# A change to a kernel

A Trainium2 kernel in raw Bass. Each change is traced through the code before it is run; then its result is given, and at the end why.

## The inputs

From the reference program:

~~~python
kernel_name = 'mk_adj_resnorm_d1_adj_r2_044b35'
_drawn_inputs = setup_inputs
def setup_inputs(seed: int=0):
    np.random.seed(seed)
    _w = jnp.asarray
    def _rec_inputs():
        import jax
        import jax.numpy as jnp
        _gk = jax.random.key(seed)
        x = -0.0005207 + 1.001 * jax.random.normal(jax.random.fold_in(_gk, 1), (4096, 128), jnp.float32)
        _a = jax.random.bernoulli(jax.random.fold_in(_gk, 2), 0.00390625, (4096, 4096))
        adj = _a.astype(jnp.int32)
        return (x, adj)
    x, adj = _rec_inputs()
    def _L0_gnn_setup():
        import jax, jax.numpy as jnp
        import numpy as np
        N = 4096
        IN_F = 128
        OUT_F = 128
        ALPHA = 0.2
        NEG_INF = -1000000000000.0
        def _xavier(key, shape, gain=1.414):
            fan_in, fan_out = (shape[0], shape[1])
            bound = gain * np.sqrt(6.0 / (fan_in + fan_out))
            return jax.random.uniform(key, shape, jnp.float32, -bound, bound)
        key = jax.random.key(seed)
        k1, k2, k3, k4 = jax.random.split(key, 4)
        inp = jax.random.normal(k1, (N, IN_F), jnp.float32)
        adj = jax.random.randint(k2, (N, N), 0, 2, jnp.int32)
        W = _xavier(k3, (IN_F, OUT_F))
        a = _xavier(k4, (2 * OUT_F, 1))
        return {'inp': inp, 'adj': adj, 'W': W, 'a': a}
    _L0_gnn_all = _L0_gnn_setup()
    _L0_gnn_in = {k: v for k, v in _L0_gnn_all.items() if k in ('W', 'a')}
    del _L0_gnn_all
    return {'x': x, 'adj': adj, 'L0_gnn_W': _L0_gnn_in['W'], 'L0_gnn_a': _L0_gnn_in['a']}
def setup_inputs(seed=0):
    import zlib
    import numpy as np
    out = dict(_drawn_inputs(seed))
    spreads = {}
    factors = {}
    for name, (base, spread) in spreads.items():
        noise = np.random.default_rng([zlib.crc32(name.encode()), seed]).standard_normal(out[name].shape)
        drawn = base * np.exp(spread * noise) if base else spread * noise
        out[name] = jnp.asarray(drawn.astype(out[name].dtype))
    for name, factor in factors.items():
        out[name] = (out[name] * factor).astype(out[name].dtype)
    return out
~~~

## The kernel

This version passes the check below.

~~~python
from contextlib import ExitStack
import numpy as np
import concourse.bass as bass
from concourse import mybir
F32 = mybir.dt.float32
BF16 = mybir.dt.bfloat16
I32 = mybir.dt.int32
ALU = mybir.AluOpType
ACT = mybir.ActivationFunctionType
AX = mybir.AxisListType
P = 128
N = 4096
TILES = 8
ROWS = TILES * P
CHUNKS = N // ROWS
STEPS = N // P
PAIR = 2
UNITS = STEPS // PAIR
ADJ_RING = 4
BODY = ADJ_RING
TURNS = UNITS // BODY
MASK_RING = 2
P_RING = 4
YW = P + 1
YS = 132
BANK = 512
SLOT = 256
ALPHA = 0.2
LIFT = 60.0
CUT = float(np.exp(np.float64(LIFT + 1.0)))
STEEP = 1.0e6
EPS = 1e-5
def gat_layer(nc, x_rows, x_cols, w_rows, w_cols, a_cols, identity, adj, out):
    with ExitStack() as ctx:
        def sb(name, shape, dt=F32):
            return ctx.enter_context(nc.sbuf_tensor(name, shape, dt))
        def sem(name):
            return ctx.enter_context(nc.semaphore(name))
        xT = sb("xT", [P, N])
        w_ext = sb("w_ext", [P, YW])
        wT = sb("wT", [P, P])
        a_sb = sb("a_sb", [P, 2])
        ident = sb("ident", [P, P])
        ones_row = sb("ones_row", [1, P])
        ones_sq = sb("ones_sq", [P, P])
        wa = sb("wa", [P, 2])
        wa1_wide = sb("wa1_wide", [P, P])
        x_sum = sb("x_sum", [P, 1])
        x_sum_wide = sb("x_sum_wide", [P, P])
        s2 = sb("s2", [P, STEPS])
        part_max = sb("part_max", [P, 1])
        top_one = sb("top_one", [1, 1])
        q_bias = sb("q_bias", [P, 1])
        f_bias = sb("f_bias", [P, 1])
        q = sb("q", [P, STEPS])
        f = sb("f", [P, STEPS])
        r = sb("r", [P, N])
        h_sum = sb("h_sum", [P, P])
        y = sb("y", [P, STEPS * YS])
        adj_ring = sb("adj_ring", [P, ADJ_RING, PAIR, ROWS], I32)
        mask_ring = sb("mask_ring", [P, MASK_RING, PAIR, ROWS], BF16)
        p_ring = sb("p_ring", [P, P_RING, ROWS])
        x_sb = sb("x_sb", [P, 2, ROWS])
        empty = sb("empty", [P, TILES])
        total = sb("total", [P, TILES])
        scale = sb("scale", [P, TILES])
        num = sb("num", [P, ROWS])
        exp_h = sb("exp_h", [P, ROWS])
        relu_h = sb("relu_h", [P, ROWS])
        elu_h = sb("elu_h", [P, ROWS])
        resid = sb("resid", [P, ROWS])
        stats = sb("stats", [P, TILES, 6])
        moments = sb("moments", [P, TILES, 2])
        eps_col = sb("eps_col", [P, 1])
        sigm_bias = sb("sigm_bias", [P, 1])
        std = sb("std", [P, TILES])
        rstd = sb("rstd", [P, TILES])
        res = sb("res", [P, 2, ROWS])
        ps = ctx.enter_context(nc.psum_tensor("ps", [P, 8 * BANK], F32))
        def acc(chunk):
            half = (chunk % 2) * 4 * BANK
            return ps[:, half:half + 4 * BANK].rearrange("p (n c) -> p n c", c=SLOT)
        y3 = y[:, :].rearrange("p (t c) -> p t c", c=YS)
        SPARE = 4 * BANK + YW + 3
        wa_ps = ps[:, SPARE:SPARE + 2]
        s2_ps = ps[:, SPARE + SLOT:SPARE + SLOT + STEPS]
        max_ps = ps[0:1, 0:P]
        top_ps = ps[:, BANK:BANK + 1]
        hsum_ps = ps[:, 2 * BANK:2 * BANK + P]
        w_landed = sem("w_landed")
        xT_landed = [sem(f"xT_landed{c}") for c in range(CHUNKS)]
        adj_landed = [sem(f"adj_landed{s}") for s in range(ADJ_RING)]
        x_landed = [sem("x_landed0"), sem("x_landed1")]
        stored = [sem("stored0"), sem("stored1")]
        consts_set = sem("consts_set")
        wa_summed = sem("wa_summed")
        wa_copied = sem("wa_copied")
        wa_spread = sem("wa_spread")
        xsum_done = sem("xsum_done")
        xsum_spread = sem("xsum_spread")
        s2_summed = sem("s2_summed")
        s2_copied = sem("s2_copied")
        part_max_done = sem("part_max_done")
        max_turned = sem("max_turned")
        top_found = sem("top_found")
        top_spread = sem("top_spread")
        bias_ready = sem("bias_ready")
        qf_ready = sem("qf_ready")
        s1_summed = sem("s1_summed")
        r_raw = sem("r_raw")
        r_ready = sem("r_ready")
        hsum_summed = sem("hsum_summed")
        hsum_copied = sem("hsum_copied")
        h_summed = sem("h_summed")
        y_ready = sem("y_ready")
        mask_ready = sem("mask_ready")
        p_ready = sem("p_ready")
        p_used = sem("p_used")
        empty_found = sem("empty_found")
        total_done = sem("total_done")
        scale_ready = sem("scale_ready")
        num_ready = sem("num_ready")
        exp_ready = sem("exp_ready")
        relu_ready = sem("relu_ready")
        elu_ready = sem("elu_ready")
        resid_ready = sem("resid_ready")
        stats_ready = sem("stats_ready")
        moments_ready = sem("moments_ready")
        std_ready = sem("std_ready")
        rstd_ready = sem("rstd_ready")
        res_ready = sem("res_ready")
        block = ctx.enter_context(nc.Block())
        @block.sync
        def _(sp):
            sp.dma_start(wT[:], w_cols).then_inc(w_landed, 16)
            sp.dma_start(a_sb[:], a_cols).then_inc(w_landed, 16)
            sp.dma_start(w_ext[:, 0:P], w_rows).then_inc(w_landed, 16)
            sp.dma_start(ident[:], identity).then_inc(w_landed, 16)
            for c in range(CHUNKS):
                sp.dma_start(xT[:, c * ROWS:(c + 1) * ROWS], x_cols[:, c * ROWS:(c + 1) * ROWS]).then_inc(xT_landed[c], 16)
            for s in range(ADJ_RING):
                sp.dma_start(adj_ring[:, s], adj[s]).then_inc(adj_landed[s], 16)
            with sp.Fori(1, CHUNKS * TURNS) as turn:
                for s in range(BODY):
                    sp.wait_ge(mask_ready, turn * BODY + (s - ADJ_RING + 1))
                    sp.dma_start(adj_ring[:, s], adj[bass.ds(turn * BODY + s, 1)].rearrange("u p k i -> p (u k) i")
                                 ).then_inc(adj_landed[s], 16)
        @block.gpsimd
        def _(pool):
            for c in range(2):
                pool.dma_start(x_sb[:, c], x_rows[c]).then_inc(x_landed[c], 16)
            for c in range(CHUNKS):
                pool.wait_ge(elu_ready, c + 1)
                pool.wait_ge(x_landed[c % 2], 16 * (c // 2 + 1))
                if c >= 1:
                    pool.wait_ge(res_ready, c)
                nc.gpsimd.tensor_tensor(resid[:], elu_h[:], x_sb[:, c % 2], ALU.add).then_inc(resid_ready, 1)
                if c + 2 < CHUNKS:
                    pool.wait_ge(resid_ready, c + 1)
                    pool.dma_start(x_sb[:, c % 2], x_rows[c + 2]).then_inc(x_landed[c % 2], 16)
                pool.wait_ge(res_ready, c + 1)
                pool.dma_start(out[c], res[:, c % 2]).then_inc(stored[c % 2], 16)
            for s in range(2):
                pool.wait_ge(stored[s], 16 * (CHUNKS // 2))
        @block.scalar
        def _(act):
            act.wait_ge(consts_set, 1)
            act.wait_ge(s2_copied, 1)
            act.wait_ge(bias_ready, 2)
            nc.scalar.activation(q[:], s2[:], ACT.Exp, bias=q_bias[:], scale=1.0 - ALPHA).then_inc(qf_ready, 1)
            nc.scalar.activation(f[:], s2[:], ACT.Exp, bias=f_bias[:], scale=ALPHA).then_inc(qf_ready, 1)
            for c in range(CHUNKS):
                act.wait_ge(s1_summed, c + 1)
                nc.scalar.activation(r[:, c * ROWS:(c + 1) * ROWS], ps[:, (c % 2) * 2 * BANK:(c % 2 + 1) * 2 * BANK], ACT.Exp,
                                     bias=q_bias[:], scale=-(1.0 - ALPHA)).then_inc(r_raw, 1)
            def mask(unit, s, landed):
                act.wait_ge(adj_landed[s], landed)
                nc.scalar.activation(mask_ring[:, s % MASK_RING], adj_ring[:, s], ACT.Sigmoid,
                                     bias=sigm_bias[:], scale=STEEP).then_inc(mask_ready, 1)
            def elu_parts(c):
                act.wait_ge(scale_ready, c + 1)
                act.wait_ge(num_ready, c + 1)
                if c >= 1:
                    act.wait_ge(elu_ready, c)
                for n in range(TILES):
                    cols = slice(n * P, (n + 1) * P)
                    e = nc.scalar.activation(exp_h[:, cols], num[:, cols], ACT.Exp, scale=scale[:, n:n + 1])
                e.then_inc(exp_ready, 1)
                for n in range(TILES):
                    cols = slice(n * P, (n + 1) * P)
                    e = nc.scalar.activation(relu_h[:, cols], num[:, cols], ACT.Relu, scale=scale[:, n:n + 1])
                e.then_inc(relu_ready, 1)
            def deviation(c):
                act.wait_ge(moments_ready, c + 1)
                nc.scalar.activation(std[:], moments[:, :, 1], ACT.Sqrt, bias=eps_col[:]).then_inc(std_ready, 1)
            for c in range(CHUNKS):
                for s in range(BODY):
                    unit = c * UNITS + s
                    if unit >= MASK_RING:
                        act.wait_ge(p_ready, PAIR * (unit - MASK_RING + 1))
                    mask(unit, s, 16 * (c * TURNS + 1))
                    if c >= 1 and s == 0:
                        elu_parts(c - 1)
                    if c >= 1 and s == 2:
                        deviation(c - 1)
                with act.Fori(c * TURNS + 1, (c + 1) * TURNS) as turn:
                    for s in range(BODY):
                        act.wait_ge(p_ready, turn * (PAIR * BODY) + PAIR * (s - MASK_RING + 1))
                        mask(None, s, turn * 16 + 16)
            elu_parts(CHUNKS - 1)
            deviation(CHUNKS - 1)
        @block.vector
        def _(dve):
            nc.vector.memset(ones_row[:], 1.0)
            nc.vector.memset(ones_sq[:], 1.0)
            nc.vector.memset(sigm_bias[:], -0.5 * STEEP)
            nc.vector.memset(eps_col[:], EPS).then_inc(consts_set, 1)
            dve.wait_ge(wa_summed, 1)
            nc.vector.tensor_copy(wa[:], wa_ps).then_inc(wa_copied, 1)
            dve.wait_ge(wa_copied, 1)
            dve.wait_ge(consts_set, 1)
            nc.vector.tensor_scalar(wa1_wide[:], ones_sq[:], wa[:, 0:1], None, ALU.mult).then_inc(wa_spread, 1)
            dve.wait_ge(w_landed, 64)
            nc.vector.tensor_copy(w_ext[:, P:YW], wa[:, 1:2]).then_inc(wa_spread, 1)
            for c in range(CHUNKS):
                dve.wait_ge(xT_landed[c], 16)
            nc.vector.reduce_sum(x_sum[:], xT[:], AX.X).then_inc(xsum_done, 1)
            dve.wait_ge(xsum_done, 1)
            nc.vector.tensor_scalar(x_sum_wide[:], ones_sq[:], x_sum[:, 0:1], None, ALU.mult).then_inc(xsum_spread, 1)
            dve.wait_ge(s2_summed, 1)
            nc.vector.reduce_max(part_max[:], s2_ps, AX.X).then_inc(part_max_done, 1)
            nc.vector.tensor_copy(s2[:], s2_ps).then_inc(s2_copied, 1)
            dve.wait_ge(max_turned, 1)
            nc.vector.reduce_max(top_one[:], max_ps, AX.X).then_inc(top_found, 1)
            dve.wait_ge(top_spread, 1)
            nc.vector.tensor_scalar(q_bias[:], top_ps, -(1.0 - ALPHA), LIFT, ALU.mult, ALU.add).then_inc(bias_ready, 1)
            nc.vector.tensor_scalar(f_bias[:], top_ps, -ALPHA, None, ALU.mult).then_inc(bias_ready, 1)
            dve.wait_ge(hsum_summed, 1)
            nc.vector.tensor_copy(h_sum[:], hsum_ps).then_inc(hsum_copied, 1)
            def cut_r(c):
                cols = r[:, c * ROWS:(c + 1) * ROWS]
                dve.wait_ge(r_raw, c + 1)
                nc.vector.tensor_scalar(cols, cols, CUT, None, ALU.min).then_inc(r_ready, 1)
            def make_y(c):
                t = slice(c * TILES, (c + 1) * TILES)
                dve.wait_ge(h_summed, c + 1)
                dve.wait_ge(qf_ready, 2)
                nc.vector.tensor_tensor(y3[:, t, 0:P], acc(1)[:, :, 0:P],
                                        f[:, t].unsqueeze(2).broadcast_to([P, TILES, P]), ALU.mult).then_inc(y_ready, 1)
                nc.vector.tensor_copy(y3[:, t, P], f[:, t]).then_inc(y_ready, 1)
            cut_r(0)
            make_y(0)
            def weigh(rows, k, q_col):
                slot = k % P_RING
                m = mask_ring[:, (k // PAIR) % MASK_RING, k % PAIR]
                nc.vector.scalar_tensor_tensor(p_ring[:, slot], rows, q_col, m, ALU.max, ALU.mult).then_inc(p_ready, 1)
            def totals(c):
                a = acc(c)
                dve.wait_ge(p_used, (c + 1) * STEPS)
                nc.vector.tensor_scalar(empty[:], a[:, :, P], 0.0, None, ALU.is_equal).then_inc(empty_found, 1)
                dve.wait_ge(empty_found, c + 1)
                nc.vector.scalar_tensor_tensor(total[:], empty[:], float(N), a[:, :, P], ALU.mult, ALU.add).then_inc(total_done, 1)
                dve.wait_ge(total_done, c + 1)
                nc.vector.reciprocal(scale[:], total[:]).then_inc(scale_ready, 1)
                dve.wait_ge(hsum_copied, 1)
                if c >= 1:
                    dve.wait_ge(relu_ready, c)
                for n in range(TILES):
                    u = nc.vector.scalar_tensor_tensor(num[:, n * P:(n + 1) * P], h_sum[:], empty[:, n:n + 1], a[:, n, 0:P],
                                                       ALU.mult, ALU.add)
                u.then_inc(num_ready, 1)
            def elu(c):
                dve.wait_ge(exp_ready, c + 1)
                dve.wait_ge(relu_ready, c + 1)
                if c >= 1:
                    dve.wait_ge(resid_ready, c)
                nc.vector.scalar_tensor_tensor(elu_h[:], exp_h[:], 1.0, relu_h[:], ALU.min, ALU.add).then_inc(elu_ready, 1)
            def row_moments(c):
                dve.wait_ge(resid_ready, c + 1)
                for n in range(TILES):
                    u = nc.vector.bn_stats(stats[:, n], resid[:, n * P:(n + 1) * P])
                u.then_inc(stats_ready, 1)
                dve.wait_ge(stats_ready, c + 1)
                for n in range(TILES):
                    u = nc.vector.bn_aggr(moments[:, n], stats[:, n])
                u.then_inc(moments_ready, 1)
            def normalise(c):
                dve.wait_ge(std_ready, c + 1)
                nc.vector.reciprocal(rstd[:], std[:]).then_inc(rstd_ready, 1)
                dve.wait_ge(rstd_ready, c + 1)
                if c >= 2:
                    dve.wait_ge(stored[c % 2], 16 * (c // 2))
                for n in range(TILES):
                    cols = slice(n * P, (n + 1) * P)
                    u = nc.vector.tensor_scalar(res[:, c % 2, cols], resid[:, cols], moments[:, n, 0:1], rstd[:, n:n + 1],
                                                ALU.subtract, ALU.mult)
                u.then_inc(res_ready, 1)
            for c in range(CHUNKS):
                rows = r[:, c * ROWS:(c + 1) * ROWS]
                dve.wait_ge(r_ready, c + 1)
                for k in range(PAIR * BODY):
                    step = c * STEPS + k
                    if k % PAIR == 0:
                        dve.wait_ge(mask_ready, step // PAIR + 1)
                    if step >= P_RING:
                        dve.wait_ge(p_used, step - P_RING + 1)
                    weigh(rows, k, q[:, k:k + 1])
                    if c == 0 and k in (1, 3, 5):
                        make_y((k + 1) // 2)
                        cut_r((k + 1) // 2)
                    if c >= 1 and k == 0:
                        totals(c - 1)
                    if c >= 1 and k == 3:
                        elu(c - 1)
                    if c >= 1 and k == 4:
                        row_moments(c - 1)
                    if c >= 1 and k == 7:
                        normalise(c - 1)
                with dve.Fori(1, TURNS) as turn:
                    for k in range(PAIR * BODY):
                        if k % PAIR == 0:
                            dve.wait_ge(mask_ready, turn * BODY + (c * UNITS + k // PAIR + 1))
                        dve.wait_ge(p_used, turn * (PAIR * BODY) + (c * STEPS + k - P_RING + 1))
                        weigh(rows, k, q[:, bass.ds(turn * (PAIR * BODY) + k, 1)])
            c = CHUNKS - 1
            totals(c)
            elu(c)
            row_moments(c)
            normalise(c)
        @block.tensor
        def _(pe):
            pe.wait_ge(w_landed, 64)
            nc.tensor.matmul(wa_ps, wT[:], a_sb[:], start=True, stop=True).then_inc(wa_summed, 1)
            pe.wait_ge(wa_copied, 1)
            for t in range(STEPS):
                if t % TILES == 0:
                    pe.wait_ge(xT_landed[t // TILES], 16)
                m = nc.tensor.matmul(s2_ps[:, t:t + 1], xT[:, t * P:(t + 1) * P], wa[:, 1:2], start=True, stop=True)
            m.then_inc(s2_summed, 1)
            pe.wait_ge(part_max_done, 1)
            nc.tensor.transpose(max_ps, part_max[:], ident[:]).then_inc(max_turned, 1)
            pe.wait_ge(xsum_spread, 1)
            nc.tensor.matmul(hsum_ps, x_sum_wide[:], w_ext[:, 0:P], start=True, stop=True).then_inc(hsum_summed, 1)
            pe.wait_ge(top_found, 1)
            nc.tensor.matmul(top_ps, ones_row[:], top_one[:], start=True, stop=True).then_inc(top_spread, 1)
            pe.wait_ge(wa_spread, 2)
            def s1_rows(c):
                for half in range(2):
                    cols = slice(c * ROWS + half * BANK, c * ROWS + (half + 1) * BANK)
                    bank = (c % 2) * 2 + half
                    m = nc.tensor.matmul(ps[:, bank * BANK:(bank + 1) * BANK], wa1_wide[:], xT[:, cols], start=True, stop=True)
                m.then_inc(s1_summed, 1)
            def h_tiles(c):
                for n in range(TILES):
                    t = c * TILES + n
                    m = nc.tensor.matmul(acc(1)[:, n, 0:P], xT[:, t * P:(t + 1) * P], w_ext[:, 0:P], start=True, stop=True)
                m.then_inc(h_summed, 1)
            pe.wait_ge(bias_ready, 2)
            pe.wait_ge(s2_copied, 1)
            s1_rows(0)
            h_tiles(0)
            pe.wait_ge(hsum_copied, 1)
            s1_rows(1)
            for c in (2, 3):
                pe.wait_ge(r_raw, c - 1)
                s1_rows(c)
            pe.wait_ge(r_raw, CHUNKS)
            def add_up(c, k, y_tile, first):
                for n in range(TILES):
                    m = nc.tensor.matmul(acc(c)[:, n, 0:YW], p_ring[:, k % P_RING, n * P:(n + 1) * P], y_tile,
                                         start=(first and n % 2 == 0), stop=True, skip_group_check=True)
                m.then_inc(p_used, 1)
            for c in range(CHUNKS):
                if c >= 2:
                    pe.wait_ge(num_ready, c - 1)
                for k in range(PAIR * BODY):
                    if c == 0 and k == 0:
                        pe.wait_ge(y_ready, 2)
                    pe.wait_ge(p_ready, c * STEPS + k + 1)
                    add_up(c, k, y3[:, k, 0:YW], k == 0)
                    if c == 0 and k in (0, 2, 4):
                        pe.wait_ge(y_ready, k + 2)
                        h_tiles(k // 2 + 1)
                if c == 0:
                    pe.wait_ge(y_ready, 2 * CHUNKS)
                with pe.Fori(1, TURNS) as turn:
                    for k in range(PAIR * BODY):
                        pe.wait_ge(p_ready, turn * (PAIR * BODY) + (c * STEPS + k + 1))
                        add_up(c, k, y[:, bass.ds(turn * (PAIR * BODY * YS) + k * YS, YW)], False)
def kernel(x, adj, L0_gnn_W, L0_gnn_a):
    import concourse.bacc as bacc
    from concourse.bass_utils import run_bass_kernel_spmd
    x, adj, W, a = (np.asarray(v) for v in (x, adj, L0_gnn_W, L0_gnn_a))
    v = adj.reshape(CHUNKS, P, TILES, CHUNKS, P, TILES // PAIR, PAIR)
    v = np.ascontiguousarray(v.transpose(0, 3, 5, 4, 6, 2, 1)).reshape(CHUNKS * UNITS, P, PAIR, ROWS)
    arrays = {
        "x_rows": x.reshape(CHUNKS, P, ROWS),
        "x_cols": np.ascontiguousarray(x.reshape(CHUNKS, P, TILES, P).transpose(3, 0, 2, 1)).reshape(P, N),
        "w_rows": W,
        "w_cols": np.ascontiguousarray(W.T),
        "a_cols": np.ascontiguousarray(a.reshape(2, P).T),
        "identity": np.eye(P, dtype=np.float32),
        "adj": v,
    }
    nc = bacc.Bacc("TRN2", target_bir_lowering=False, num_devices=1)
    aps = [nc.dram_tensor(n, list(v.shape), mybir.dt.from_np(v.dtype), kind="ExternalInput").ap() for n, v in arrays.items()]
    out = nc.dram_tensor("out", [CHUNKS, P, ROWS], F32, kind="ExternalOutput").ap()
    gat_layer(nc, *aps, out)
    result = run_bass_kernel_spmd(nc, [arrays], core_ids=[0])
    return result.results[0]["out"].reshape(N, P)
~~~

## The check

Each version is built for the chip and then run in the instruction-level simulator with its race detector on. The run must end, and the outputs must be finite and agree with the reference within bounds. A version can fail by a data race, a semaphore race, a deadlock, NaN or inf, wrong values, a read of memory that it has not written, or a refusal by the build. The simulator fills memory that was never written with NaN and refuses most reads of bytes that still belong to an earlier tile.

## Change 1, to the kernel above

~~~diff
--- before.py
+++ after.py
@@ -19,8 +19,12 @@
 ADJ_RING = 4
 BODY = ADJ_RING
 TURNS = UNITS // BODY
-MASK_RING = 2
-P_RING = 4
+MASK_RING = BODY
+P_RING = PAIR * BODY
+GROUP = 2
+GROUPS = TILES // GROUP
+GROUPED = 4
+TOTALS_AT = 7
 YW = P + 1
 YS = 132
 BANK = 512
@@ -37,7 +41,7 @@
         def sem(name):
             return ctx.enter_context(nc.semaphore(name))
         xT = sb("xT", [P, N])
-        w_ext = sb("w_ext", [P, YW])
+        w_sb = sb("w_sb", [P, P])
         wT = sb("wT", [P, P])
         a_sb = sb("a_sb", [P, 2])
         ident = sb("ident", [P, P])
@@ -45,9 +49,9 @@
         ones_sq = sb("ones_sq", [P, P])
         wa = sb("wa", [P, 2])
         wa1_wide = sb("wa1_wide", [P, P])
-        x_sum = sb("x_sum", [P, 1])
+        halves = sb("halves", [P, N // 2])
+        table_junk = sb("table_junk", [P, 1])
         x_sum_wide = sb("x_sum_wide", [P, P])
-        s2 = sb("s2", [P, STEPS])
         part_max = sb("part_max", [P, 1])
         top_one = sb("top_one", [1, 1])
         q_bias = sb("q_bias", [P, 1])
@@ -80,26 +84,28 @@
         def acc(chunk):
             half = (chunk % 2) * 4 * BANK
             return ps[:, half:half + 4 * BANK].rearrange("p (n c) -> p n c", c=SLOT)
+        def s1_ps(chunk):
+            bank = 4 + 2 * (chunk % 2)
+            return ps[:, bank * BANK:(bank + 2) * BANK]
         y3 = y[:, :].rearrange("p (t c) -> p t c", c=YS)
-        SPARE = 4 * BANK + YW + 3
-        wa_ps = ps[:, SPARE:SPARE + 2]
-        s2_ps = ps[:, SPARE + SLOT:SPARE + SLOT + STEPS]
-        max_ps = ps[0:1, 0:P]
-        top_ps = ps[:, BANK:BANK + 1]
-        hsum_ps = ps[:, 2 * BANK:2 * BANK + P]
+        wa_ps = acc(0)[:, 0, P:P + 2]
+        s2_ps = acc(0)[:, 1, P:P + STEPS]
+        top_ps = acc(0)[:, 2, P:P + 1]
+        max_ps = acc(0)[0:1, 3, P:2 * P]
+        hsum_ps = acc(1)[:, 0, P:2 * P]
         w_landed = sem("w_landed")
         xT_landed = [sem(f"xT_landed{c}") for c in range(CHUNKS)]
         adj_landed = [sem(f"adj_landed{s}") for s in range(ADJ_RING)]
         x_landed = [sem("x_landed0"), sem("x_landed1")]
         stored = [sem("stored0"), sem("stored1")]
+        last_stored = sem("last_stored")
         consts_set = sem("consts_set")
         wa_summed = sem("wa_summed")
         wa_copied = sem("wa_copied")
-        wa_spread = sem("wa_spread")
+        wa1_spread = sem("wa1_spread")
         xsum_done = sem("xsum_done")
         xsum_spread = sem("xsum_spread")
         s2_summed = sem("s2_summed")
-        s2_copied = sem("s2_copied")
         part_max_done = sem("part_max_done")
         max_turned = sem("max_turned")
         top_found = sem("top_found")
@@ -113,9 +119,11 @@
         hsum_copied = sem("hsum_copied")
         h_summed = sem("h_summed")
         y_ready = sem("y_ready")
+        first_mask = sem("first_mask")
         mask_ready = sem("mask_ready")
         p_ready = sem("p_ready")
         p_used = sem("p_used")
+        last_sums = sem("last_sums")
         empty_found = sem("empty_found")
         total_done = sem("total_done")
         scale_ready = sem("scale_ready")
@@ -124,18 +132,16 @@
         relu_ready = sem("relu_ready")
         elu_ready = sem("elu_ready")
         resid_ready = sem("resid_ready")
+        last_resid = sem("last_resid")
         stats_ready = sem("stats_ready")
         moments_ready = sem("moments_ready")
         std_ready = sem("std_ready")
         rstd_ready = sem("rstd_ready")
         res_ready = sem("res_ready")
+        last_res_ready = sem("last_res_ready")
         block = ctx.enter_context(nc.Block())
         @block.sync
         def _(sp):
-            sp.dma_start(wT[:], w_cols).then_inc(w_landed, 16)
-            sp.dma_start(a_sb[:], a_cols).then_inc(w_landed, 16)
-            sp.dma_start(w_ext[:, 0:P], w_rows).then_inc(w_landed, 16)
-            sp.dma_start(ident[:], identity).then_inc(w_landed, 16)
             for c in range(CHUNKS):
                 sp.dma_start(xT[:, c * ROWS:(c + 1) * ROWS], x_cols[:, c * ROWS:(c + 1) * ROWS]).then_inc(xT_landed[c], 16)
             for s in range(ADJ_RING):
@@ -145,11 +151,30 @@
                     sp.wait_ge(mask_ready, turn * BODY + (s - ADJ_RING + 1))
                     sp.dma_start(adj_ring[:, s], adj[bass.ds(turn * BODY + s, 1)].rearrange("u p k i -> p (u k) i")
                                  ).then_inc(adj_landed[s], 16)
+            for half in range(2):
+                cols = slice(half * ROWS // 2, (half + 1) * ROWS // 2)
+                sp.wait_ge(last_res_ready, half + 1)
+                sp.dma_start(out[CHUNKS - 1][:, cols], res[:, (CHUNKS - 1) % 2, cols]).then_inc(last_stored, 16)
+            sp.wait_ge(last_stored, 32)
         @block.gpsimd
         def _(pool):
             for c in range(2):
                 pool.dma_start(x_sb[:, c], x_rows[c]).then_inc(x_landed[c], 16)
             for c in range(CHUNKS):
+                pool.wait_ge(xT_landed[c], 16)
+            width = N // 2
+            nc.gpsimd.tensor_tensor(halves[:, 0:width], xT[:, 0:width], xT[:, width:N], ALU.add).then_inc(xsum_done, 1)
+            folds = 1
+            while width > 1:
+                width //= 2
+                pool.wait_ge(xsum_done, folds)
+                nc.gpsimd.tensor_tensor(halves[:, 0:width], halves[:, 0:width], halves[:, width:2 * width], ALU.add
+                                        ).then_inc(xsum_done, 1)
+                folds += 1
+            pool.wait_ge(xsum_done, folds)
+            pool.wait_ge(consts_set, 1)
+            nc.gpsimd.tensor_scalar(x_sum_wide[:], ones_sq[:], halves[:, 0:1], None, ALU.mult).then_inc(xsum_spread, 1)
+            for c in range(CHUNKS - 1):
                 pool.wait_ge(elu_ready, c + 1)
                 pool.wait_ge(x_landed[c % 2], 16 * (c // 2 + 1))
                 if c >= 1:
@@ -160,55 +185,70 @@
                     pool.dma_start(x_sb[:, c % 2], x_rows[c + 2]).then_inc(x_landed[c % 2], 16)
                 pool.wait_ge(res_ready, c + 1)
                 pool.dma_start(out[c], res[:, c % 2]).then_inc(stored[c % 2], 16)
-            for s in range(2):
-                pool.wait_ge(stored[s], 16 * (CHUNKS // 2))
+            pool.wait_ge(stored[0], 32)
+            pool.wait_ge(stored[1], 16)
         @block.scalar
         def _(act):
+            act.dma_start(wT[:], w_cols).then_inc(w_landed, 16)
+            act.dma_start(a_sb[:], a_cols).then_inc(w_landed, 16)
+            act.dma_start(w_sb[:, 0:P], w_rows).then_inc(w_landed, 16)
+            act.dma_start(ident[:], identity).then_inc(w_landed, 16)
             act.wait_ge(consts_set, 1)
-            act.wait_ge(s2_copied, 1)
+            nc.scalar.activation(table_junk[:], eps_col[:], ACT.Exp)
             act.wait_ge(bias_ready, 2)
-            nc.scalar.activation(q[:], s2[:], ACT.Exp, bias=q_bias[:], scale=1.0 - ALPHA).then_inc(qf_ready, 1)
-            nc.scalar.activation(f[:], s2[:], ACT.Exp, bias=f_bias[:], scale=ALPHA).then_inc(qf_ready, 1)
-            for c in range(CHUNKS):
+            nc.scalar.activation(q[:], s2_ps, ACT.Exp, bias=q_bias[:], scale=1.0 - ALPHA).then_inc(qf_ready, 1)
+            nc.scalar.activation(f[:], s2_ps, ACT.Exp, bias=f_bias[:], scale=ALPHA).then_inc(qf_ready, 1)
+            def make_r(c):
                 act.wait_ge(s1_summed, c + 1)
-                nc.scalar.activation(r[:, c * ROWS:(c + 1) * ROWS], ps[:, (c % 2) * 2 * BANK:(c % 2 + 1) * 2 * BANK], ACT.Exp,
+                nc.scalar.activation(r[:, c * ROWS:(c + 1) * ROWS], s1_ps(c), ACT.Exp,
                                      bias=q_bias[:], scale=-(1.0 - ALPHA)).then_inc(r_raw, 1)
-            def mask(unit, s, landed):
+            make_r(0)
+            make_r(1)
+            def mask(s, landed, count=1):
                 act.wait_ge(adj_landed[s], landed)
-                nc.scalar.activation(mask_ring[:, s % MASK_RING], adj_ring[:, s], ACT.Sigmoid,
-                                     bias=sigm_bias[:], scale=STEEP).then_inc(mask_ready, 1)
-            def elu_parts(c):
-                act.wait_ge(scale_ready, c + 1)
-                act.wait_ge(num_ready, c + 1)
-                if c >= 1:
-                    act.wait_ge(elu_ready, c)
-                for n in range(TILES):
+                nc.scalar.activation(mask_ring[:, s], adj_ring[:, s], ACT.Sigmoid,
+                                     bias=sigm_bias[:], scale=STEEP).then_inc(mask_ready, count)
+            def elu_parts(g, before, tiles):
+                act.wait_ge(scale_ready, g + 1)
+                act.wait_ge(num_ready, g + 1)
+                if before:
+                    act.wait_ge(elu_ready, before)
+                for n in tiles:
                     cols = slice(n * P, (n + 1) * P)
                     e = nc.scalar.activation(exp_h[:, cols], num[:, cols], ACT.Exp, scale=scale[:, n:n + 1])
                 e.then_inc(exp_ready, 1)
-                for n in range(TILES):
+                for n in tiles:
                     cols = slice(n * P, (n + 1) * P)
                     e = nc.scalar.activation(relu_h[:, cols], num[:, cols], ACT.Relu, scale=scale[:, n:n + 1])
                 e.then_inc(relu_ready, 1)
-            def deviation(c):
-                act.wait_ge(moments_ready, c + 1)
+            def deviation(c, groups):
+                act.wait_ge(moments_ready, groups)
                 nc.scalar.activation(std[:], moments[:, :, 1], ACT.Sqrt, bias=eps_col[:]).then_inc(std_ready, 1)
             for c in range(CHUNKS):
                 for s in range(BODY):
                     unit = c * UNITS + s
+                    if unit == 0:
+                        act.wait_ge(first_mask, 1)
+                        continue
                     if unit >= MASK_RING:
                         act.wait_ge(p_ready, PAIR * (unit - MASK_RING + 1))
-                    mask(unit, s, 16 * (c * TURNS + 1))
-                    if c >= 1 and s == 0:
-                        elu_parts(c - 1)
+                    mask(s, 16 * (c * TURNS + 1), 2 if unit == 1 else 1)
                     if c >= 1 and s == 2:
-                        deviation(c - 1)
+                        elu_parts(c - 1, c - 1, range(TILES))
+                    if c >= 1 and s == 3:
+                        deviation(c - 1, c)
                 with act.Fori(c * TURNS + 1, (c + 1) * TURNS) as turn:
                     for s in range(BODY):
                         act.wait_ge(p_ready, turn * (PAIR * BODY) + PAIR * (s - MASK_RING + 1))
-                        mask(None, s, turn * 16 + 16)
-            elu_parts(CHUNKS - 1)
-            deviation(CHUNKS - 1)
+                        mask(s, turn * 16 + 16)
+                if c == 0:
+                    make_r(2)
+                    make_r(3)
+            nc.scalar.activation(table_junk[:], eps_col[:], ACT.Exp)
+            for g in range(GROUPS):
+                elu_parts(CHUNKS - 1 + g, CHUNKS - 1, range(g * GROUP, (g + 1) * GROUP))
+            nc.scalar.activation(table_junk[:], eps_col[:], ACT.Sqrt)
+            deviation(CHUNKS - 1, CHUNKS - 1 + GROUPS)
         @block.vector
         def _(dve):
             nc.vector.memset(ones_row[:], 1.0)
@@ -219,24 +259,16 @@
             nc.vector.tensor_copy(wa[:], wa_ps).then_inc(wa_copied, 1)
             dve.wait_ge(wa_copied, 1)
             dve.wait_ge(consts_set, 1)
-            nc.vector.tensor_scalar(wa1_wide[:], ones_sq[:], wa[:, 0:1], None, ALU.mult).then_inc(wa_spread, 1)
-            dve.wait_ge(w_landed, 64)
-            nc.vector.tensor_copy(w_ext[:, P:YW], wa[:, 1:2]).then_inc(wa_spread, 1)
-            for c in range(CHUNKS):
-                dve.wait_ge(xT_landed[c], 16)
-            nc.vector.reduce_sum(x_sum[:], xT[:], AX.X).then_inc(xsum_done, 1)
-            dve.wait_ge(xsum_done, 1)
-            nc.vector.tensor_scalar(x_sum_wide[:], ones_sq[:], x_sum[:, 0:1], None, ALU.mult).then_inc(xsum_spread, 1)
+            nc.vector.tensor_scalar(wa1_wide[:], ones_sq[:], wa[:, 0:1], None, ALU.mult).then_inc(wa1_spread, 1)
             dve.wait_ge(s2_summed, 1)
             nc.vector.reduce_max(part_max[:], s2_ps, AX.X).then_inc(part_max_done, 1)
-            nc.vector.tensor_copy(s2[:], s2_ps).then_inc(s2_copied, 1)
             dve.wait_ge(max_turned, 1)
             nc.vector.reduce_max(top_one[:], max_ps, AX.X).then_inc(top_found, 1)
             dve.wait_ge(top_spread, 1)
             nc.vector.tensor_scalar(q_bias[:], top_ps, -(1.0 - ALPHA), LIFT, ALU.mult, ALU.add).then_inc(bias_ready, 1)
             nc.vector.tensor_scalar(f_bias[:], top_ps, -ALPHA, None, ALU.mult).then_inc(bias_ready, 1)
-            dve.wait_ge(hsum_summed, 1)
-            nc.vector.tensor_copy(h_sum[:], hsum_ps).then_inc(hsum_copied, 1)
+            dve.wait_ge(adj_landed[0], 16)
+            nc.vector.tensor_scalar(mask_ring[:, 0], adj_ring[:, 0], 0.0, None, ALU.is_gt).then_inc(first_mask, 1)
             def cut_r(c):
                 cols = r[:, c * ROWS:(c + 1) * ROWS]
                 dve.wait_ge(r_raw, c + 1)
@@ -245,88 +277,123 @@
                 t = slice(c * TILES, (c + 1) * TILES)
                 dve.wait_ge(h_summed, c + 1)
                 dve.wait_ge(qf_ready, 2)
-                nc.vector.tensor_tensor(y3[:, t, 0:P], acc(1)[:, :, 0:P],
+                nc.vector.tensor_tensor(y3[:, t, 0:P], acc(min(c, 1))[:, :, 0:P],
                                         f[:, t].unsqueeze(2).broadcast_to([P, TILES, P]), ALU.mult).then_inc(y_ready, 1)
                 nc.vector.tensor_copy(y3[:, t, P], f[:, t]).then_inc(y_ready, 1)
+            make_y(0)
             cut_r(0)
-            make_y(0)
             def weigh(rows, k, q_col):
-                slot = k % P_RING
                 m = mask_ring[:, (k // PAIR) % MASK_RING, k % PAIR]
-                nc.vector.scalar_tensor_tensor(p_ring[:, slot], rows, q_col, m, ALU.max, ALU.mult).then_inc(p_ready, 1)
-            def totals(c):
+                nc.vector.scalar_tensor_tensor(p_ring[:, k % P_RING], rows, q_col, m, ALU.max, ALU.mult).then_inc(p_ready, 1)
+            def totals(c, g, before, tiles):
                 a = acc(c)
-                dve.wait_ge(p_used, (c + 1) * STEPS)
-                nc.vector.tensor_scalar(empty[:], a[:, :, P], 0.0, None, ALU.is_equal).then_inc(empty_found, 1)
-                dve.wait_ge(empty_found, c + 1)
-                nc.vector.scalar_tensor_tensor(total[:], empty[:], float(N), a[:, :, P], ALU.mult, ALU.add).then_inc(total_done, 1)
-                dve.wait_ge(total_done, c + 1)
-                nc.vector.reciprocal(scale[:], total[:]).then_inc(scale_ready, 1)
+                t = slice(tiles[0], tiles[-1] + 1)
+                nc.vector.tensor_scalar(empty[:, t], a[:, t, P], 0.0, None, ALU.is_equal).then_inc(empty_found, 1)
+                dve.wait_ge(empty_found, g + 1)
+                nc.vector.scalar_tensor_tensor(total[:, t], empty[:, t], float(N), a[:, t, P], ALU.mult, ALU.add
+                                               ).then_inc(total_done, 1)
+                dve.wait_ge(total_done, g + 1)
+                nc.vector.reciprocal(scale[:, t], total[:, t]).then_inc(scale_ready, 1)
                 dve.wait_ge(hsum_copied, 1)
-                if c >= 1:
-                    dve.wait_ge(relu_ready, c)
-                for n in range(TILES):
+                if before:
+                    dve.wait_ge(relu_ready, before)
+                for n in tiles:
                     u = nc.vector.scalar_tensor_tensor(num[:, n * P:(n + 1) * P], h_sum[:], empty[:, n:n + 1], a[:, n, 0:P],
                                                        ALU.mult, ALU.add)
                 u.then_inc(num_ready, 1)
-            def elu(c):
-                dve.wait_ge(exp_ready, c + 1)
-                dve.wait_ge(relu_ready, c + 1)
-                if c >= 1:
-                    dve.wait_ge(resid_ready, c)
-                nc.vector.scalar_tensor_tensor(elu_h[:], exp_h[:], 1.0, relu_h[:], ALU.min, ALU.add).then_inc(elu_ready, 1)
-            def row_moments(c):
-                dve.wait_ge(resid_ready, c + 1)
-                for n in range(TILES):
+            def elu(g, before, tiles):
+                cols = slice(tiles[0] * P, (tiles[-1] + 1) * P)
+                dve.wait_ge(exp_ready, g + 1)
+                dve.wait_ge(relu_ready, g + 1)
+                if before:
+                    dve.wait_ge(resid_ready, before)
+                nc.vector.scalar_tensor_tensor(elu_h[:, cols], exp_h[:, cols], 1.0, relu_h[:, cols], ALU.min, ALU.add
+                                               ).then_inc(elu_ready, 1)
+            def row_moments(g, tiles):
+                for n in tiles:
                     u = nc.vector.bn_stats(stats[:, n], resid[:, n * P:(n + 1) * P])
                 u.then_inc(stats_ready, 1)
-                dve.wait_ge(stats_ready, c + 1)
-                for n in range(TILES):
+                dve.wait_ge(stats_ready, g + 1)
+                for n in tiles:
                     u = nc.vector.bn_aggr(moments[:, n], stats[:, n])
                 u.then_inc(moments_ready, 1)
-            def normalise(c):
+            def inverse_deviation(c):
                 dve.wait_ge(std_ready, c + 1)
                 nc.vector.reciprocal(rstd[:], std[:]).then_inc(rstd_ready, 1)
                 dve.wait_ge(rstd_ready, c + 1)
-                if c >= 2:
-                    dve.wait_ge(stored[c % 2], 16 * (c // 2))
-                for n in range(TILES):
+            def normalise(c, tiles):
+                for n in tiles:
                     cols = slice(n * P, (n + 1) * P)
                     u = nc.vector.tensor_scalar(res[:, c % 2, cols], resid[:, cols], moments[:, n, 0:1], rstd[:, n:n + 1],
                                                 ALU.subtract, ALU.mult)
-                u.then_inc(res_ready, 1)
+                return u
             for c in range(CHUNKS):
                 rows = r[:, c * ROWS:(c + 1) * ROWS]
                 dve.wait_ge(r_ready, c + 1)
                 for k in range(PAIR * BODY):
                     step = c * STEPS + k
-                    if k % PAIR == 0:
+                    if step == 0:
+                        dve.wait_ge(first_mask, 1)
+                    elif step % PAIR == 0:
                         dve.wait_ge(mask_ready, step // PAIR + 1)
                     if step >= P_RING:
                         dve.wait_ge(p_used, step - P_RING + 1)
                     weigh(rows, k, q[:, k:k + 1])
-                    if c == 0 and k in (1, 3, 5):
-                        make_y((k + 1) // 2)
-                        cut_r((k + 1) // 2)
-                    if c >= 1 and k == 0:
-                        totals(c - 1)
-                    if c >= 1 and k == 3:
-                        elu(c - 1)
-                    if c >= 1 and k == 4:
-                        row_moments(c - 1)
-                    if c >= 1 and k == 7:
-                        normalise(c - 1)
-                with dve.Fori(1, TURNS) as turn:
+                    if c == 0 and k in (2, 5, 7):
+                        make_y((k + 1) // 3 + (k == 7))
+                    if c == 0 and k == 7:
+                        dve.wait_ge(hsum_summed, 1)
+                        nc.vector.tensor_copy(h_sum[:], hsum_ps).then_inc(hsum_copied, 1)
+                        cut_r(1)
+                    if c >= 1 and k == TOTALS_AT:
+                        dve.wait_ge(p_used, c * STEPS)
+                        totals(c - 1, c - 1, c - 1, range(TILES))
+                def turn_of_steps(turn, between):
                     for k in range(PAIR * BODY):
                         if k % PAIR == 0:
                             dve.wait_ge(mask_ready, turn * BODY + (c * UNITS + k // PAIR + 1))
                         dve.wait_ge(p_used, turn * (PAIR * BODY) + (c * STEPS + k - P_RING + 1))
                         weigh(rows, k, q[:, bass.ds(turn * (PAIR * BODY) + k, 1)])
+                        if between:
+                            between(k)
+                def last_stages(k):
+                    if k == 1:
+                        elu(c - 1, c - 1, range(TILES))
+                    if k == 4:
+                        dve.wait_ge(resid_ready, c)
+                        row_moments(c - 1, range(TILES))
+                    if k == 6:
+                        inverse_deviation(c - 1)
+                        if c - 1 >= 2:
+                            dve.wait_ge(stored[(c - 1) % 2], 16 * ((c - 1) // 2))
+                        normalise(c - 1, range(TILES)).then_inc(res_ready, 1)
+                if c >= 1:
+                    turn_of_steps(1, last_stages)
+                with dve.Fori(2 if c >= 1 else 1, TURNS) as turn:
+                    turn_of_steps(turn, None)
+                if c == 0:
+                    cut_r(2)
+                    cut_r(3)
             c = CHUNKS - 1
-            totals(c)
-            elu(c)
-            row_moments(c)
-            normalise(c)
+            def last_moments(g):
+                tiles = range(g * GROUP, (g + 1) * GROUP)
+                cols = slice(g * GROUP * P, (g + 1) * GROUP * P)
+                elu(c + g, c, tiles)
+                dve.wait_ge(elu_ready, c + g + 1)
+                nc.vector.tensor_tensor(resid[:, cols], elu_h[:, cols], x_sb[:, c % 2, cols], ALU.add).then_inc(last_resid, 1)
+                dve.wait_ge(last_resid, g + 1)
+                row_moments(c + g, tiles)
+            dve.wait_ge(x_landed[c % 2], 32)
+            for g in range(GROUPS):
+                dve.wait_ge(last_sums, g + 1)
+                totals(c, c + g, c, range(g * GROUP, (g + 1) * GROUP))
+                if g >= 1:
+                    last_moments(g - 1)
+            last_moments(GROUPS - 1)
+            inverse_deviation(c)
+            dve.wait_ge(stored[c % 2], 16)
+            for half in range(2):
+                normalise(c, range(half * TILES // 2, (half + 1) * TILES // 2)).then_inc(last_res_ready, 1)
         @block.tensor
         def _(pe):
             pe.wait_ge(w_landed, 64)
@@ -337,56 +404,73 @@
                     pe.wait_ge(xT_landed[t // TILES], 16)
                 m = nc.tensor.matmul(s2_ps[:, t:t + 1], xT[:, t * P:(t + 1) * P], wa[:, 1:2], start=True, stop=True)
             m.then_inc(s2_summed, 1)
-            pe.wait_ge(part_max_done, 1)
-            nc.tensor.transpose(max_ps, part_max[:], ident[:]).then_inc(max_turned, 1)
-            pe.wait_ge(xsum_spread, 1)
-            nc.tensor.matmul(hsum_ps, x_sum_wide[:], w_ext[:, 0:P], start=True, stop=True).then_inc(hsum_summed, 1)
-            pe.wait_ge(top_found, 1)
-            nc.tensor.matmul(top_ps, ones_row[:], top_one[:], start=True, stop=True).then_inc(top_spread, 1)
-            pe.wait_ge(wa_spread, 2)
             def s1_rows(c):
                 for half in range(2):
                     cols = slice(c * ROWS + half * BANK, c * ROWS + (half + 1) * BANK)
-                    bank = (c % 2) * 2 + half
-                    m = nc.tensor.matmul(ps[:, bank * BANK:(bank + 1) * BANK], wa1_wide[:], xT[:, cols], start=True, stop=True)
+                    m = nc.tensor.matmul(s1_ps(c)[:, half * BANK:(half + 1) * BANK], wa1_wide[:], xT[:, cols],
+                                         start=True, stop=True)
                 m.then_inc(s1_summed, 1)
             def h_tiles(c):
                 for n in range(TILES):
                     t = c * TILES + n
-                    m = nc.tensor.matmul(acc(1)[:, n, 0:P], xT[:, t * P:(t + 1) * P], w_ext[:, 0:P], start=True, stop=True)
+                    m = nc.tensor.matmul(acc(min(c, 1))[:, n, 0:P], xT[:, t * P:(t + 1) * P], w_sb[:, 0:P],
+                                         start=True, stop=True)
                 m.then_inc(h_summed, 1)
-            pe.wait_ge(bias_ready, 2)
-            pe.wait_ge(s2_copied, 1)
+            pe.wait_ge(part_max_done, 1)
+            nc.tensor.transpose(max_ps, part_max[:], ident[:]).then_inc(max_turned, 1)
+            pe.wait_ge(wa1_spread, 1)
             s1_rows(0)
+            pe.wait_ge(consts_set, 1)
+            pe.wait_ge(top_found, 1)
+            nc.tensor.matmul(top_ps, ones_row[:], top_one[:], start=True, stop=True).then_inc(top_spread, 1)
             h_tiles(0)
-            pe.wait_ge(hsum_copied, 1)
             s1_rows(1)
-            for c in (2, 3):
-                pe.wait_ge(r_raw, c - 1)
-                s1_rows(c)
-            pe.wait_ge(r_raw, CHUNKS)
-            def add_up(c, k, y_tile, first):
-                for n in range(TILES):
+            def add_up(c, k, tiles, y_tile, first):
+                for n in tiles:
                     m = nc.tensor.matmul(acc(c)[:, n, 0:YW], p_ring[:, k % P_RING, n * P:(n + 1) * P], y_tile,
                                          start=(first and n % 2 == 0), stop=True, skip_group_check=True)
-                m.then_inc(p_used, 1)
+                return m
             for c in range(CHUNKS):
+                if c == 1:
+                    pe.wait_ge(r_raw, CHUNKS)
                 if c >= 2:
                     pe.wait_ge(num_ready, c - 1)
                 for k in range(PAIR * BODY):
                     if c == 0 and k == 0:
                         pe.wait_ge(y_ready, 2)
+                        pe.wait_ge(qf_ready, 2)
                     pe.wait_ge(p_ready, c * STEPS + k + 1)
-                    add_up(c, k, y3[:, k, 0:YW], k == 0)
-                    if c == 0 and k in (0, 2, 4):
-                        pe.wait_ge(y_ready, k + 2)
-                        h_tiles(k // 2 + 1)
+                    add_up(c, k, range(TILES), y3[:, k, 0:YW], k == 0).then_inc(p_used, 1)
+                    if c == 0 and k in (0, 3, 5):
+                        if k == 0:
+                            pe.wait_ge(r_raw, 2)
+                        made = (k + 1) // 2
+                        pe.wait_ge(y_ready, 2 * made + 2 if k else 2)
+                        if k == 5:
+                            pe.wait_ge(xsum_spread, 1)
+                            nc.tensor.matmul(hsum_ps, x_sum_wide[:], w_sb[:, 0:P], start=True, stop=True
+                                             ).then_inc(hsum_summed, 1)
+                        h_tiles({0: 1, 3: 2, 5: 3}[k])
                 if c == 0:
                     pe.wait_ge(y_ready, 2 * CHUNKS)
-                with pe.Fori(1, TURNS) as turn:
+                    pe.wait_ge(hsum_copied, 1)
+                    s1_rows(2)
+                    s1_rows(3)
+                turns = TURNS - 1 if c == CHUNKS - 1 else TURNS
+                with pe.Fori(1, turns) as turn:
                     for k in range(PAIR * BODY):
                         pe.wait_ge(p_ready, turn * (PAIR * BODY) + (c * STEPS + k + 1))
-                        add_up(c, k, y[:, bass.ds(turn * (PAIR * BODY * YS) + k * YS, YW)], False)
+                        add_up(c, k, range(TILES), y[:, bass.ds(turn * (PAIR * BODY * YS) + k * YS, YW)], False
+                               ).then_inc(p_used, 1)
+            c = CHUNKS - 1
+            for k in range(STEPS - PAIR * BODY, STEPS - GROUPED):
+                pe.wait_ge(p_ready, c * STEPS + k + 1)
+                add_up(c, k, range(TILES), y3[:, k, 0:YW], False).then_inc(p_used, 1)
+            pe.wait_ge(p_ready, CHUNKS * STEPS)
+            for g in range(GROUPS):
+                for k in range(STEPS - GROUPED, STEPS):
+                    m = add_up(c, k, range(g * GROUP, (g + 1) * GROUP), y3[:, k, 0:YW], False)
+                m.then_inc(last_sums, 1)
 def kernel(x, adj, L0_gnn_W, L0_gnn_a):
     import concourse.bacc as bacc
     from concourse.bass_utils import run_bass_kernel_spmd
~~~

### Trace

1. Inventory, in diff order.
 - Constants: MASK_RING 2→4, P_RING 4→8, plus GROUP=2, GROUPS=4, GROUPED=4 and TOTALS_AT=7.
 - SBUF: w_ext becomes w_sb; x_sum and s2 go; halves and table_junk arrive.
 - PSUM: s1_ps(c) takes banks 4-5 or 6-7. wa_ps and s2_ps move to bank 0, top_ps and max_ps to bank 1, hsum_ps to bank 4.
 - Semaphores: first_mask, last_sums, last_resid, last_stored and last_res_ready are new; s2_copied goes; wa_spread becomes wa1_spread.
 - sync: weight loads leave; two last stores arrive.
 - gpsimd: a folding sum of xT, spread to x_sum_wide; CHUNKS-1 output turns.
 - scalar: weight loads, table warmers, q/f read s2_ps directly, r made in two parts, unit 0's mask skipped, last chunk by groups.
 - vector: unit 0's mask, make_y at k 2, 5, 7, totals at k 7, other stages in turn 1, grouped tail.
 - tensor: h_tiles(0) into acc(0), new waits before h_tiles(1..3), s1_rows(2,3) after the head, peeled last turn.

2. Space. Per partition: xT, r and y take 16384+16384+16896 = 49664. adj_ring 32768, mask_ring 16384 and p_ring 32768 bring 131584. halves, x_sb and res add 24576, giving 156160. The five ROWS buffers add 20480, giving 176640. The small tensors add about 4.8 KB, so about 181 KB. The Trainium skill's SBUF page gives about 208 KiB usable, so this closes. PSUM stays at 8 banks.

3. Setup values. The four weight loads still raise w_landed to 64, and PE waits for 64 before using wT, a_sb, w_sb or ident. `wa_copied` covers `wa[:, 1:2]`. Every fold on gpsimd waits for its predecessor: widths 1024 down to 1 give 11 folds, and xsum_done reaches 12, which equals `folds`. x_sum_wide reads ones_sq after consts_set. No unwritten read appears.

4. Operands. gpsimd touches SBUF only. The new DVE mask reads int32 SBUF and writes bf16 SBUF. ACT may read s2_ps in PSUM. None is illegal for its engine and memory.

5. Mask counts. Is mask_ready short by one because ACT skips unit 0? ACT waits `first_mask, 1`, and unit 1 increments by `2 if unit == 1 else 1`. So mask_ready is 2 after unit 1, 3 after unit 2 and 4 after unit 3. DVE needs 2 at k=2, 3 at k=4 and 4 at k=6. SP's first refill of slot 0 waits for 1, met only after unit 1, which follows first_mask and so follows DVE's read of adj slot 0. This closes.

6. PSUM near the start. PE issues the top_ps matmul into bank 1 and then `h_tiles(0)`, which writes acc(0), columns 0:128 of each slot, in banks 0-3. DVE reads top_ps (bank 1, column 128 of slot 2), and ACT reads s2_ps (bank 0, slot 1, columns 128-159). The bytes are disjoint. Does anything order h_tiles(0) after those reads? The removed `pe.wait_ge(bias_ready, 2)` was such an order, and `pe.wait_ge(qf_ready, 2)` now stands only before add_up. So nothing does. The skill's PSUM page says that two engines in one bank and quadrant at once collide even at disjoint columns. This is a possible bank conflict, dependent on timing: ACT's reads come after both biases, by when PE may have left bank 0. DVE's reads of bank 1 lie closer to slots 2 and 3.

7. First chunk, DVE side. `make_y(0)` waits h_summed 1 and qf_ready 2, and y_ready becomes 2. cut_r(0) follows, then weigh k=0,1,2. At k=2 the argument is (2+1)//3 + 0 = 1: make_y(1) waits h_summed 2 and leaves y_ready at 4. Weigh k=3,4,5 follows; P_RING is 8, so no p_used wait applies. At k=5, 6//3 = 2: make_y(2) waits `h_summed, c + 1`, which is 3. At k=7, 8//3 + 1 = 3 gives make_y(3).

8. First chunk, PE side. h_tiles(0) gives h_summed 1. At k=0 PE waits y_ready 2, qf_ready 2 and p_ready 1, runs add_up, then waits r_raw 2. ACT supplies that from make_r(0) and make_r(1), whose s1_rows are already issued. y_ready 2 is met, h_tiles(1) runs and h_summed is 2. DVE can finish make_y(1). PE goes on through k=1, 2 and 3, with p_ready 2, 3 and 4 supplied by weigh.

9. After add_up at k=3: `made = (k + 1) // 2` is 2, and `pe.wait_ge(y_ready, 2 * made + 2 if k else 2)`. Does the conditional bind so that the value is 4? Python reads it as `(2 * made + 2) if k else 2`, so the wait is for 6. Only make_y increments y_ready, twice a call, and after make_y(0) and make_y(1) it is 4. The remaining two increments must come from make_y(2), which waits for h_summed 3.

10. Who raises h_summed to 3? Only h_tiles(2), which PE issues after the wait of step 9. The earlier increments are h_tiles(0) and h_tiles(1), for a total of 2. So PE waits for y_ready 6 while DVE waits at k=5 for h_summed 3. No other engine increments either semaphore. The cycle closes on every schedule.

11. Could DVE stop earlier, or bypass this? weigh k=4 needs mask_ready 3, which ACT gives from unit 2 without a p_ready wait, as unit < MASK_RING. weigh 5 needs nothing more. DVE therefore reaches make_y(2) and stops there. At k=5 PE would ask for 2*3+2 = 8, again one make_y too many before h_tiles(3). The other engines only drain: ACT's fourth mask, in its loop, needs p_ready 2 and later ones need more weighs, SP waits on mask_ready, and gpsimd waits on elu_ready 1.

12. The rest, briefly. The last groups use bank 4+g for tiles 2g and 2g+1, so totals of group g read a bank PE has left. The peeled turn's four ordinary steps, k = 24..27, raise p_used to 124, while DVE's last wait is 3*32+31-8+1 = 120. hsum_ps is read after make_y(3), whose wait for h_summed 4 follows the h_tiles(3) writes to bank 4. No further fault there.

13. Weighing. The circular wait between `y_ready` 6 on PE and `h_summed` 3 on DVE is certain on every schedule. The bank conflict of step 6 lies earlier in time, but it touches disjoint bytes and depends on overlap, so it ranks second as the alternative first report. The forecast is a deadlock in the first chunk, after PE's step k=3.

Verdict before the run: it deadlocks (chance of passing: 2 in 100).

### Result

The version failed with a data race.

~~~text
PsumBankConflict: PSUM bank conflict (core 0): DVE READ(ps) and the earlier PE WRITE(ps) both use PSUM bank 1, partitions 0-31, and nothing orders them: the earlier instruction is PE instruction #41 and engine DVE is only synchronized with PE instructions through #37.
Prior Instruction I-1330 :  PE Matmult out=[dt.float32@ps_set+768:[[4096, 128], [1, 128]]] in=[dt.float32@w_sb_set:[[128, 128], [1, 128]], dt.float32@xT_set+384:[[4096, 128], [1, 128]]] start_tensor_calc=True stop_tensor_calc=True tile_size=(128, 128) tile_position=(0, 0) 
Current Instruction I-463 : DVE TensorScalarPtr wait:S[top_spread]>=1 out=[dt.float32@q_bias_set:[[1, 128], [1, 1]]] in=[dt.float32@ps_set+640:[[4096, 128], [1, 1]], -0.8, 60] op0=AluOpType.mult reverse0=False op1=AluOpType.add reverse1=False apply_transpose=False is_tensor_scalar_addr=False is_scalar_tensor_tensor=False is_tensor_tensor_scan=False negate_second_output=False  update:S[bias_ready]++1
~~~

## Why change 1 failed

Another version passed the same check. Against the failing version (the hunks that bear on the fault; 5 others are left out):

~~~diff
--- before.py
+++ after.py
@@ -88,10 +90,11 @@
             bank = 4 + 2 * (chunk % 2)
             return ps[:, bank * BANK:(bank + 2) * BANK]
         y3 = y[:, :].rearrange("p (t c) -> p t c", c=YS)
-        wa_ps = acc(0)[:, 0, P:P + 2]
-        s2_ps = acc(0)[:, 1, P:P + STEPS]
-        top_ps = acc(0)[:, 2, P:P + 1]
-        max_ps = acc(0)[0:1, 3, P:2 * P]
+        last_bank = ps[:, 7 * BANK:8 * BANK]
+        s2_ps = last_bank[:, 0:STEPS]
+        wa_ps = last_bank[:, STEPS:STEPS + 2]
+        top_ps = last_bank[:, STEPS + 2:STEPS + 3]
+        max_ps = last_bank[0:1, P:2 * P]
         hsum_ps = acc(1)[:, 0, P:2 * P]
         w_landed = sem("w_landed")
         xT_landed = [sem(f"xT_landed{c}") for c in range(CHUNKS)]
@@ -424,6 +429,7 @@
             pe.wait_ge(top_found, 1)
             nc.tensor.matmul(top_ps, ones_row[:], top_one[:], start=True, stop=True).then_inc(top_spread, 1)
             h_tiles(0)
+            pe.wait_ge(qf_ready, 2)
             s1_rows(1)
             def add_up(c, k, tiles, y_tile, first):
                 for n in tiles:
@@ -438,19 +444,17 @@
                 for k in range(PAIR * BODY):
                     if c == 0 and k == 0:
                         pe.wait_ge(y_ready, 2)
-                        pe.wait_ge(qf_ready, 2)
                     pe.wait_ge(p_ready, c * STEPS + k + 1)
                     add_up(c, k, range(TILES), y3[:, k, 0:YW], k == 0).then_inc(p_used, 1)
-                    if c == 0 and k in (0, 3, 5):
-                        if k == 0:
-                            pe.wait_ge(r_raw, 2)
-                        made = (k + 1) // 2
-                        pe.wait_ge(y_ready, 2 * made + 2 if k else 2)
-                        if k == 5:
+                    if c == 0 and k in H_AT:
+                        nodes = H_AT.index(k) + 1
+                        pe.wait_ge(r_raw, 2)
+                        pe.wait_ge(y_ready, 2 * nodes)
+                        if nodes == CHUNKS - 1:
                             pe.wait_ge(xsum_spread, 1)
-                            nc.tensor.matmul(hsum_ps, x_sum_wide[:], w_sb[:, 0:P], start=True, stop=True
+                            nc.tensor.matmul(hsum_ps, x_sum_wide[:], w_sb[:], start=True, stop=True
                                              ).then_inc(hsum_summed, 1)
-                        h_tiles({0: 1, 3: 2, 5: 3}[k])
+                        h_tiles(nodes)
                 if c == 0:
                     pe.wait_ge(y_ready, 2 * CHUNKS)
                     pe.wait_ge(hsum_copied, 1)
~~~

`top_ps = acc(0)[:, 2, P:P + 1]` is element 640, bank 1. PE writes it, raises top_spread and goes straight on to `h_tiles(0)`, now aimed at `acc(min(c, 1))`, which is acc(0). PE matmuls counted from 1: wa 1, s2 32, transpose 1, `s1_rows(0)` 2 and top_ps 1 make 37. `h_tiles(0)` tile 3 is then #41, at element 3·256 = 768 of bank 1. DVE's q_bias read (I-463) waits only for top_spread, so it is ordered through #37 and meets I-1330 unordered. The columns differ, but the message and the PSUM page both judge by bank and quadrant.

The passing kernel held this with `pe.wait_ge(bias_ready, 2)` and `pe.wait_ge(s2_copied, 1)` before its h_tiles, which wrote only acc(1).

The repair moves wa, s2, top and max into `last_bank`, bank 7, so `h_tiles(0)` (banks 0-3) shares no bank with them. It also puts `pe.wait_ge(qf_ready, 2)` before `s1_rows(1)`, which writes banks 6 and 7. qf_ready 2 follows ACT's s2_ps reads and, through bias_ready, DVE's top_ps reads. That is a cure.

A chip would be harmed if the accesses overlap in time: the PSUM page gives a `PSUM_COLLISION` error and wrong data for the reader. Not run.

The trace in hindsight. Step 13 went wrong. Step 6 had found this very pair, then step 13 ranked it second because it "touches disjoint bytes and depends on overlap". It assumed that the detector needs a real overlap. The absence of any wait between `.then_inc(top_spread, 1)` and `h_tiles(0)` is itself the race, reached long before k=3.

The deadlock of steps 9 and 10 recounts correctly (y_ready 4 against a wait for 6), not run. `pe.wait_ge(y_ready, 2 * nodes)` removes it.

Step 12's "No further fault there" skipped ACT's order for c >= 1. `elu_parts` at s == 2 waits for num_ready from totals at k 7, yet weigh k=6 needs the mask of s 3, issued afterwards. `deviation` at s == 3 likewise waits for moments made in turn 1, whose masks come later. Both are cycles, not run. The printed hunks do not show how the passing version orders these calls.

To carry over. When scratch PSUM slices move into banks that another engine's matmuls fill, or a wait before those matmuls is dropped, check each remaining read by bank and quadrant for a semaphore order. Rank an unordered pair met early in the program above a later deadlock.
